# A change to a kernel

A Trainium2 kernel in Tile for eight cores. Each change is traced through the code before it is run; then its result is given, and at the end why.

## The inputs

From the reference program:

~~~python
kernel_name = 'mk_recurrent_d1_jaxref_r8_9c4b99'
~~~

The reference program's inputs, by name, type and shape, before any split over the cores:

~~~text
L0_attn_u: bfloat16 [2, 1024, 512]
L0_attn_Lambda_ri: bfloat16 [64, 2]
L0_attn_p_ri: bfloat16 [64, 2]
L0_attn_q_ri: bfloat16 [64, 2]
L0_attn_Vc_ri: bfloat16 [64, 64, 2]
L0_attn_Ct_ri: bfloat16 [1, 64, 2]
L0_attn_Bp: bfloat16 [64, 1]
L0_attn_D: bfloat16 [1]
L0_attn_log_step: bfloat16 [1]
L0_ffn_w1: bfloat16 [1376, 512]
L0_ffn_w3: bfloat16 [1376, 512]
L0_ffn_w2: bfloat16 [512, 1376]
L0_ffn_lora_A1: bfloat16 [16, 512]
L0_ffn_lora_B1: bfloat16 [1376, 16]
L0_ffn_lora_A3: bfloat16 [16, 512]
L0_ffn_lora_B3: bfloat16 [1376, 16]
L0_ffn_lora_A2: bfloat16 [16, 1376]
L0_ffn_lora_B2: bfloat16 [512, 16]
~~~

## The kernel

This version passes the check below.

~~~python
import math
import ml_dtypes
import numpy as np
import concourse.bass as bass
import concourse.tile as tile
from concourse import mybir
from concourse.libnrt import (
    PhysicalAddress,
    get_dma_mask_from_physical,
    logical_to_physical_core_id,
)
F32 = mybir.dt.float32
BF16 = mybir.dt.bfloat16
ALU = mybir.AluOpType
ACTF = mybir.ActivationFunctionType
AX = mybir.AxisListType
ENG = mybir.EngineType
DIM, HID, R, NST, L = 512, 1376, 16, 64, 512
U32 = mybir.dt.uint32
SEG = 172
NWARM = 9
GROUP = [list(range(8))]
def input_shard_spec():
    return {"L0_attn_u": ("core_a", ("core_b", "hbm"), None)}
def _tables():
    l = np.arange(L)
    al = np.pi * l / L
    c, sn = np.cos(al), np.sin(al)
    c[L // 2] = 0.0
    cs = np.stack([c, sn]).reshape(2, 2, L // 2).transpose(1, 0, 2)
    cs = np.repeat(cs.reshape(2, L), 64, axis=0).astype(np.float32)
    r = np.arange(128)[:, None, None]
    u = np.arange(4)[None, ::-1, None]
    k = np.arange(4)[None, None, :]
    w = np.exp(1j * np.pi * (128 * k + r) / L) * np.exp(1j * np.pi * k * u / 2)
    w = w * np.exp(2j * np.pi * r * u / L) / L
    wre = np.stack([w.real, -w.imag], axis=-1)
    wim = np.stack([w.imag, w.real], axis=-1)
    wz = np.concatenate([wre, wim], axis=1).reshape(128, 64)
    cr = np.cos(np.pi * (128 * np.arange(4)[None, :] + np.arange(128)[:, None]) / L)
    ph = 2 * np.pi * np.arange(128)[:, None] * np.arange(128)[None, ::-1] / 128
    two = np.zeros((128, 128))
    two[0:64] = np.tile(np.eye(64), (1, 2))
    tab = np.concatenate([cr, wz, two], axis=1).astype(np.float32)
    dft = np.concatenate([np.cos(ph), -np.sin(ph)], axis=1).astype(np.float32)
    return tuple(np.ascontiguousarray(a) for a in (tab, dft, cs))
def kernel(tc: tile.TileContext, ins: dict, outs: list) -> None:
    nc = tc.nc
    V, S, G, PE = nc.vector, nc.scalar, nc.gpsimd, nc.tensor
    x_d = ins["L0_attn_u"][0]
    out_d = outs[0].rearrange("b t d -> (b t) d")
    w1, w3, w2 = ins["L0_ffn_w1"], ins["L0_ffn_w3"], ins["L0_ffn_w2"]
    eye = np.eye(128)
    tab_n, dft_n, cs_n = _tables()
    tab_d = nc.inline_tensor(np.concatenate([tab_n, cs_n, dft_n], axis=1), name="tab_r")
    id_d = nc.inline_tensor(
        np.concatenate([eye, eye[::-1]], axis=1).astype(ml_dtypes.bfloat16), name="tab_id"
    )
    kpad = nc.dram_tensor("kpad", [1, 128 + L], BF16)
    with (
        tc.sbuf_pool(name="keep", bufs=1) as kp,
        tc.sbuf_pool(name="work", bufs=3) as wk,
        tc.psum_pool(name="ph", bufs=2) as ph,
        tc.psum_pool(name="po", bufs=1) as po,
        tc.psum_pool(name="pt", bufs=2) as pt,
    ):
        def dap(t, off, ap):
            v = t[tuple([slice(0, 1)] + [slice(None)] * (len(t.shape) - 1))]
            return bass.AP(tensor=v.tensor, offset=v.offset + off, ap=ap)
        x = kp.tile([128, 2, DIM], BF16, name="x")
        idj = kp.tile([128, 256], BF16, name="idj")
        ident = idj[:, 0:128]
        x1 = [kp.tile([128, 8, 256], BF16, name=f"x1_{t}") for t in range(2)]
        x1.append(kp.tile([128, 4, 256], BF16, name="x1_2"))
        x3 = [kp.tile([128, 8, 256], BF16, name=f"x3_{t}") for t in range(2)]
        x3.append(kp.tile([128, 4, 256], BF16, name="x3_2"))
        xr = kp.tile([128, 4, 256], BF16, name="xr")
        x2 = kp.tile([128, 17, 348], BF16, name="x2")
        aa = kp.tile([128, DIM], BF16, name="aa")
        bs = [kp.tile([32, 4, 2, 4, R], BF16, name=f"bs{i}") for i in range(2)]
        bl = [kp.tile([44, 8, R], BF16, name=f"bl{i}") for i in range(2)]
        bb = kp.tile([32, 5, 4, 2, 2, 32], BF16, name="bb")
        br = kp.tile([64, 8, 2, 2, 32], BF16, name="br")
        b2 = kp.tile([128, 4, R], BF16, name="b2")
        prm = kp.tile([NST, 4, 2], BF16, name="prm")
        vc = kp.tile([NST, NST, 2], BF16, name="vc")
        bp = kp.tile([NST, NST], BF16, name="bp")
        ls = kp.tile([NST, 1], BF16, name="ls")
        dsk = kp.tile([1, 1], BF16, name="dsk")
        tabs = kp.tile([128, 196 + L + 256], F32, name="tabs")
        tab, cs, dft = tabs[:, 0:196], tabs[:, 196 : 196 + L], tabs[:, 196 + L :]
        def ldw(eng, xt, w, t):
            for n in range(2):
                for a2 in range(2):
                    p = 64 * n + 32 * a2
                    if t < 2:
                        src = dap(w, (2 * t + n) * DIM + 256 * a2,
                                  [[4 * DIM, 32], [SEG * DIM, 8], [1, 256]])
                    else:
                        src = dap(w, (SEG * n + 128) * DIM + 256 * a2,
                                  [[DIM, 32], [2 * SEG * DIM, 4], [1, 256]])
                    eng.dma_start(out=xt[p : p + 32], in_=src)
        def late(i):
            G.dma_start(
                out=bl[i][:], in_=dap(ins[LB[i]], 128 * R, [[R, 44], [SEG * R, 8], [1, R]])
            )
        LB = ("L0_ffn_lora_B1", "L0_ffn_lora_B3")
        mh = kp.tile([128, 1], F32, name="mh")
        zer = kp.tile([128, 1], F32, name="zer")
        wz = kp.tile([128, 512], BF16, name="wz")
        zro = kp.tile([1, 128], BF16, name="zro")
        xn = kp.tile([128, 2, DIM], BF16, name="xn")
        xnT = [kp.tile([128, 4, 256], BF16, name=f"xnT{i}") for i in range(2)]
        xnS = kp.tile([128, 4, 256], BF16, name="xnS")
        low = kp.tile([128, 256], BF16, name="low")
        lowt = kp.tile([128, 256], F32, name="lowt")
        mk2 = kp.tile([128, 2], F32, name="mk2")
        aT = kp.tile([128, 4, 128], BF16, name="aT")
        bT = kp.tile([128, 2, 6, 128], BF16, name="bT")
        gT = kp.tile([128, 6, 2, 256], BF16, name="gT")
        y1 = [kp.tile([128, 4, 4, 32, 2], BF16, name=f"y1_{t}") for t in range(5)]
        y3 = [kp.tile([128, 4, 4, 32, 2], BF16, name=f"y3_{t}") for t in range(5)]
        yr = kp.tile([128, 4, 4, 32, 2], BF16, name="yr")
        y2f = kp.tile([128, 2, 2, 17, 32, 2], BF16, name="y2f")
        y2b = kp.tile([128, 3, 17, 32], BF16, name="y2b")
        b2x = kp.tile([128, 4, 4, 32], BF16, name="b2x")
        b2T = kp.tile([128, DIM], BF16, name="b2T")
        s_sb = kp.tile([128, L], BF16, name="s_sb")
        low2 = kp.tile([128, 256], BF16, name="low2")
        opp = po.tile([128, 2, 2, 256], F32, name="opp")
        ops = [opp[:, t].rearrange("p a b -> p (a b)") for t in range(2)]
        order = tc.manual_schedule()
        order.__enter__()
        nc.sync.dma_start(out=x[:, 0, :], in_=x_d[0:128, :])
        S.dma_start(out=x[:, 1, :], in_=x_d[128:256, :])
        nc.sync.dma_start(out=idj[:], in_=id_d[:, :])
        V.memset(zer[:], 0.0)
        V.memset(wz[:], 0.0)
        V.memset(mh[:], -0.5)
        V.memset(mk2[:], 0.0)
        for i in range(2):
            for n in range(2):
                V.memset(mk2[64 * n + 32 * i : 64 * n + 32 * i + 32, i : i + 1], 2.0)
        V.memset(aa[0:64], 0.0)
        V.memset(bb[:], 0.0)
        SY = nc.sync
        ldw(SY, x1[0], w1, 0)
        ldw(SY, x3[0], w3, 0)
        for i, nm in enumerate(("L0_ffn_lora_A1", "L0_ffn_lora_A3")):
            SY.dma_start(out=aa[32 * i : 32 * i + R, :], in_=ins[nm][:, :])
        for i in range(2):
            SY.dma_start(
                out=bs[i][:].rearrange("j a n t r -> j (a n) (t r)"),
                in_=dap(ins[LB[i]], 0, [[4 * R, 32], [SEG * R, 8], [1, 4 * R]]),
            )
        ldw(SY, x1[1], w1, 1)
        SY.dma_start(out=tabs[:], in_=tab_d[:, :])
        ldw(SY, x3[1], w3, 1)
        def ldp(i, nm):
            G.dma_start(out=prm[:, i, :], in_=dap(ins["L0_attn_" + nm], 0, [[2, NST], [1, 2]]))
        G.dma_start(out=bp[:], in_=dap(ins["L0_attn_Bp"], 0, [[0, NST], [1, NST]]))
        G.dma_start(out=vc[:], in_=ins["L0_attn_Vc_ri"][:, :, :])
        ldp(1, "p_ri")
        ldp(2, "Ct_ri")
        S.activation(out=zro[:], in_=wz[0:1, 0:128], func=ACTF.Silu)
        S.copy(out=xr[:].rearrange("p a d -> p (a d)")[:, 0:512], in_=wz[:])
        S.copy(out=xr[:].rearrange("p a d -> p (a d)")[:, 512:1024], in_=wz[:])
        S.copy(out=bT[:, :, 5], in_=wz[:, 0:256].rearrange("p (i c) -> p i c", i=2))
        S.copy(out=x2[:, 16, 0:348], in_=wz[:, 0:348])
        brf = br[:].rearrange("p a b c d -> p (a b c d)")
        for h in range(2):
            S.copy(out=brf[:, 512 * h : 512 * h + 512], in_=wz[0:64, :])
        S.copy(out=x2[:, 0:16, 344:348], in_=wz[:, 0:64].rearrange("p (a d) -> p a d", d=4))
        def ld2(a):
            SY.dma_start(
                out=x2[32 * a : 32 * a + 32, 0:16, 0:344],
                in_=w2[:, 344 * a : 344 * (a + 1)].rearrange("(b j) o -> j b o", j=32),
            )
        ld2(0)
        ldw(SY, x1[2], w1, 2)
        ld2(1)
        ldw(SY, x3[2], w3, 2)
        ld2(2)
        ld2(3)
        for i, w in enumerate((w1, w3)):
            for a2 in range(2):
                for n in range(2):
                    p = 64 * i + 32 * a2 + 16 * n
                    SY.dma_start(
                        out=xr[p : p + 12],
                        in_=dap(w, (SEG * n + 160) * DIM + 256 * a2,
                                [[DIM, 12], [2 * SEG * DIM, 4], [1, 256]]),
                    )
        def warm(k, n):
            for i in range(k):
                PE.matmul(ops[0][:, 0:n], lhsT=wz[:, 0:128], rhs=wz[:, 0:n], start=True, stop=True)
        warm(8, 512)
        mvs, rss, ves = [], [], []
        for t in range(2):
            mvs.append(wk.tile([128, 2], F32, name="mv"))
            rss.append(wk.tile([128, 1], F32, name="rs"))
            ves.append(wk.tile([128, 1], F32, name="ve"))
        def stats(t):
            st = wk.tile([128, 6], F32, name="st")
            V.bn_stats(out=st[:], in_=x[:, t, :])
            return st
        def rstd(t, st):
            V.bn_aggr(out=mvs[t][:], in_=st[:])
            V.tensor_scalar_add(out=ves[t][:], in0=mvs[t][:, 1:2], scalar1=1e-5)
            G.tensor_tensor(out=rss[t][:], in0=ves[t][:], in1=mh[:], op=ALU.pow)
        def norm(t):
            V.tensor_scalar(
                out=xn[:, t, :], in0=x[:, t, :], scalar1=mvs[t][:, 0:1], scalar2=rss[t][:],
                op0=ALU.subtract, op1=ALU.mult,
            )
        rstd(0, stats(0))
        ldp(3, "q_ri")
        st1 = stats(1)
        norm(0)
        rstd(1, st1)
        norm(1)
        def flip(y, xt):
            V.transpose(
                y[:].rearrange("p q a j e -> p q a (j e)").bitcast(U32),
                xt.bitcast(U32).rearrange("p a (i q) -> p q a i", q=4),
            )
        def fl(y, xs, u):
            flip(y[u], xs[u // 2][:, slice(u % 2, 8, 2) if u < 4 else slice(0, 4), :])
        ldp(0, "Lambda_ri")
        G.dma_start(out=ls[:], in_=dap(ins["L0_attn_log_step"], 0, [[0, NST], [1, 1]]))
        T2 = [slice(0, 128), slice(128, 256)]
        FT = slice(0, 256)
        tps = []
        for t in range(2):
            for h in range(2):
                pool, nm = (ph, "hp") if t and h else (pt, "tp")
                tp = pool.tile([128, 4, 128], BF16, name=nm)
                tps.append(tp)
                for k in range(4):
                    for n in range(2):
                        PE.transpose(
                            tp[64 * n : 64 * n + 64, k, :], xn[:, t, 4 * h + k : DIM : 8], ident
                        )
            for h in range(2):
                S.copy(out=xnT[h][:, :, T2[t]], in_=tps[2 * t + h][:])
        fl(y1, x1, 0)
        fl(y3, x3, 0)
        s4 = S4(nc, kp, pt, prm, vc, bp, ls, dsk, cs, tab, dft, kpad, idj[:, 128:256])
        s4.vb()
        S.copy(out=aa[64:128], in_=aa[0:64])
        fl(y1, x1, 1)
        fl(y3, x3, 1)
        s4.params()
        for i in range(2):
            for n in range(2):
                V.tensor_copy(
                    out=bb[:, 0:4, :, n, i, 0:R],
                    in_=bs[i][:].rearrange("j a v (h n) r -> j n (v h) a r", n=2)[:, n],
                )
        def mk_aT():
            ap = pt.tile([128, 4, 128], BF16, name="tp")
            for k in range(4):
                for n in range(2):
                    PE.transpose(ap[64 * n : 64 * n + 64, k, :], aa[:, 4 * n + k : DIM : 8], ident)
            S.copy(out=aT[:], in_=ap[:])
        def mk_bT():
            tp = pt.tile([128, 4, 128], BF16, name="tp")
            for g in range(4):
                for a in range(4):
                    PE.transpose(
                        tp[:, g, 32 * a : 32 * a + 32],
                        bb[:, g, a].rearrange("j n i r -> j (n i r)"), idj[0:32, 0:32],
                    )
            for i in range(2):
                S.mul(out=bT[:, i, 0:4], in_=tp[:], mul=mk2[:, i : i + 1])
        def mk_bT2():
            tp = pt.tile([128, 128], BF16, name="tp")
            tr = pt.tile([128, 128], BF16, name="tp")
            for a in range(4):
                PE.transpose(
                    tp[:, 32 * a : 32 * a + 32],
                    bb[:, 4, a].rearrange("j n i r -> j (n i r)"), idj[0:32, 0:32],
                )
            for m in range(8):
                PE.transpose(
                    tr[:, 16 * m : 16 * m + 12],
                    br[32:44, m].rearrange("j n i r -> j (n i r)"), idj[32:44, 32:44],
                )
            for i in range(2):
                S.mul(out=bT[:, i, 4], in_=tp[:], mul=mk2[:, i : i + 1])
                S.mul(
                    out=bT[:, i, 5].rearrange("p (m j) -> p m j", j=16)[:, :, 0:12],
                    in_=tr[:].rearrange("p (m j) -> p m j", j=16)[:, :, 0:12],
                    mul=mk2[:, i : i + 1],
                )
        def mk_low():
            lps = [opp[:, n, 0] for n in range(2)]
            for k in range(4):
                for n in range(2):
                    q = slice(64 * n, 64 * n + 64)
                    PE.matmul(
                        lps[n], lhsT=aT[q, k, :], rhs=xnT[n][q, k, :], start=k == 0, stop=k == 3,
                        tile_position=(64 * n, 0),
                    )
            S.copy(out=lowt[:], in_=lps[0])
            return lambda: V.tensor_tensor(out=low[:], in0=lps[1], in1=lowt[:], op=ALU.add)
        def main(hp, y, i, ts=FT, st=None):
            st = i == 0 if st is None else st
            for k in range(8):
                for n in range(2):
                    q = slice(64 * n, 64 * n + 64)
                    PE.matmul(
                        hp[:, n, i, ts], lhsT=y[q, k // 2, :, :, k % 2].rearrange("p a j -> p (a j)"),
                        rhs=xnT[k // 4][q, k % 4, ts], start=k == 0 and st, stop=False, tile_position=(64 * n, 0),
                        skip_group_check=True,
                    )
        def lora(hp, g, n, i, m, ts):
            p = slice(64 * n, 64 * n + 64)
            PE.matmul(
                hp[:, n, m, ts], lhsT=bT[p, i, 2 * (g % 2) + g // 2 if g < 4 else g, :], rhs=low[p, ts], start=False, stop=True,
                tile_position=(64 * n, 0), skip_group_check=True,
            )
        def acts(hp, u, ts, e):
            sg = wk.tile([128, 2, 256], BF16, name="sg")
            h3 = wk.tile([128, 2, 256], BF16, name="h3")
            if u < 5:
                S.activation(out=sg[:, :, ts], in_=hp[:, :, 0, ts], func=ACTF.Silu)
                S.copy(out=h3[:, :, ts], in_=hp[:, :, 1, ts])
                return lambda: e.tensor_tensor(
                    out=gT[:, u, :, ts], in0=h3[:, :, ts], in1=sg[:, :, ts], op=ALU.mult
                )
            S.activation(out=sg[:, 0, ts], in_=hp[:, 0, 0, ts], func=ACTF.Silu)
            return lambda: V.tensor_tensor(
                out=gT[:, 5, 0, ts], in0=hp[:, 1, 0, ts], in1=sg[:, 0, ts], op=ALU.mult
            )
        hps = {}
        def loras(u, ts=FT, e=V):
            hp = hps[u]
            if u < 5:
                for i in range(2):
                    for n in range(2):
                        lora(hp, u, n, i, i, ts)
            else:
                for n in range(2):
                    lora(hp, u, n, n, 0, ts)
            return acts(hp, u, ts, e)
        def new(u):
            hps[u] = opp if u == 2 else ph.tile([128, 2, 2, 256], F32, name="hp")
        def xns(t):
            tp = pt.tile([128, 4, 128], BF16, name="tp")
            for k in range(4):
                PE.transpose(tp[:, k, :], xn[:, t, 128 * k : 128 * k + 128], ident)
            S.copy(out=xnS[:, :, t * 128 : (t + 1) * 128], in_=tp[:])
        new(0)
        main(hps[0], y1[0], 0, T2[0])
        main(hps[0], y3[0], 1, T2[0])
        main(hps[0], y1[0], 0, T2[1], False)
        main(hps[0], y3[0], 1, T2[1])
        mk_aT()
        mk_bT()
        new(1)
        main(hps[1], y1[1], 0)
        mlow = mk_low()
        def w2c(g, n):
            if g < 4:
                return y2f[:, g % 2, g // 2, :, :, n]
            return y2b[:, n if g == 4 else 2]
        chunks = [(g, n) for g in range(5) for n in range(2)] + [(5, 0)]
        pieces = [(0, 0, 256), (0, 256, 512), (1, 0, 256), (1, 256, 512)]
        fin = [kp.tile([128, c1 - c0], BF16, name=f"fin{i}") for i, (t, c0, c1) in enumerate(pieces)]
        def conv(t):
            spt = pt.tile([128, L], F32, name="tp")
            for m in range(4):
                PE.matmul(
                    spt[:, 128 * m :], lhsT=xnS[:, m, T2[t]],
                    rhs=s4.hrev[:, L - 1 : 128 * m - 1 if m else None : -1],
                    start=m == 0, stop=m == 3, skip_group_check=True,
                )
            return spt
        def down_low(l2, i0, i1):
            for i in range(i0, i1):
                g, n = chunks[i]
                q = 32 * (i % 4)
                PE.matmul(
                    l2[q : q + 32, :], lhsT=w2c(g, n)[:, 16, :], rhs=gT[:, g, n],
                    start=i < 4, stop=i > 6, tile_position=(0, q),
                )
        def bank(pc):
            return opp[:, pc, 0] if pc < 2 else hps[pc + 4][:, 0, 0]
        def dmain(pc, i0, i1):
            t, c0, c1 = pieces[pc]
            for i in range(i0, i1):
                g, n = chunks[i]
                PE.matmul(
                    bank(pc), lhsT=gT[:, g, n, T2[t]],
                    rhs=w2c(g, n)[:, c0 // 32 : c1 // 32, :], start=i == 0, stop=False,
                )
        def dlow(pc):
            t, c0, c1 = pieces[pc]
            PE.matmul(bank(pc), lhsT=low2[:, T2[t]], rhs=b2T[:, c0:c1], start=False, stop=True)
        def down(pc, sv):
            t, c0, c1 = pieces[pc]
            op = bank(pc)
            sg2 = wk.tile([128, DIM], BF16, name="sg2")
            n = c1 - c0
            S.activation(out=sg2[:, 0:n], in_=op, func=ACTF.Silu)
            pr = wk.tile([128, DIM], BF16, name="pr")
            def tail():
                V.tensor_tensor(
                    out=pr[:, 0:n], in0=sg2[:, 0:n], in1=sv[:, c0:c1], op=ALU.mult
                )
                V.tensor_tensor(out=fin[pc][:], in0=pr[:, 0:n], in1=x[:, t, c0:c1], op=ALU.add)
            return tail
        xf = x2[:].bitcast(U32)
        def flip2(v, k):
            V.transpose(
                y2f[:, v, k].rearrange("p b j e -> p b (j e)").bitcast(U32),
                xf[:, :, 86 * v + k : 86 * v + k + 64 : 2],
            )
        fl(y1, x1, 2)
        fl(y1, x1, 3)
        mlow()
        fl(y3, x3, 2)
        s4.replicate()
        main(hps[1], y3[1], 1)
        s4.grid_a()
        s4.grid_f()
        s4.square()
        fl(y3, x3, 3)
        m0 = loras(0)
        m1 = loras(1, e=G)
        s4.grid_b()
        s4.grid_c()
        m0()
        fl(y1, x1, 4)
        fl(y3, x3, 4)
        G.dma_start(out=dsk[:], in_=dap(ins["L0_attn_D"], 0, [[1, 1], [1, 1]]))
        for i in range(2):
            late(i)
        for a in range(4):
            G.dma_start(
                out=x2[32 * a : 32 * a + R, 16, 0:344],
                in_=ins["L0_ffn_lora_A2"][:, 344 * a : 344 * (a + 1)],
            )
        G.dma_start(out=b2[:], in_=ins["L0_ffn_lora_B2"].rearrange("(p k) r -> p k r", k=4))
        for i in range(2):
            G.tensor_copy(
                out=bb[:, 4, :, :, i, 0:R], in_=bl[i][0:32].rearrange("j (a n) r -> j a n r", n=2)
            )
            G.tensor_copy(out=br[32:44, :, i, i, 0:R], in_=bl[i][32:44])
        G.dma_start(out=kpad[0:1, L : L + 128], in_=zro[:])
        s4.skip()
        m1()
        new(2)
        main(hps[2], y1[2], 0)
        main(hps[2], y3[2], 1)
        m2 = loras(2, e=G)
        m2()
        new(3)
        main(hps[3], y1[3], 0)
        mk_bT2()
        main(hps[3], y3[3], 1)
        m3 = loras(3, e=G)
        m3()
        s4.kernel_a()
        G.memset(b2x[:], 0.0)
        G.tensor_scalar(
            out=b2x[:, :, :, 0:R], in0=b2[:].unsqueeze(2).broadcast_to([128, 4, 4, R]),
            scalar1=2.0, scalar2=None, op0=ALU.mult,
        )
        flip2(0, 0)
        s4.evac()
        s4.chain()
        flip2(1, 0)
        flip(yr, xr[:])
        new(4)
        main(hps[4], y1[4], 0)
        xns(0)
        main(hps[4], y3[4], 1)
        xns(1)
        s4.kernel_b()
        m4 = loras(4)
        new(5)
        main(hps[5], yr, 0)
        m5 = loras(5)
        dmain(0, 0, 4)
        dmain(1, 0, 4)
        flip2(0, 1)
        flip2(1, 1)
        for n in range(2):
            V.transpose(y2b[:, n], x2[:, :, SEG * n + 128 : SEG * n + 160])
        m4()
        rem = x2[:, :, 160:176]
        aps = [list(d) for d in rem.ap]
        V.transpose(
            y2b[:, 2].rearrange("p b (n s) -> p b n s", n=2),
            bass.AP(tensor=rem.tensor, offset=rem.offset, ap=aps[:2] + [[SEG, 2]] + aps[2:]),
        )
        m5()
        tp = pt.tile([128, 4, 128], BF16, name="tp")
        for k in range(4):
            PE.transpose(tp[:, k, :], b2x[:, k].rearrange("p c r -> p (c r)"), ident)
        S.copy(out=b2T[:].rearrange("p (f k) -> p k f", k=4), in_=tp[:])
        new(6)
        new(7)
        l2 = hps[6][:, 1, 0]
        dmain(0, 4, 8)
        dmain(1, 4, 8)
        down_low(l2, 0, 11)
        V.tensor_copy(out=low2[:], in_=l2)
        dmain(0, 8, 11)
        dmain(1, 8, 11)
        dlow(0)
        dlow(1)
        sp0 = conv(0)
        sp1 = conv(1)
        for t in [down(0, sp0), down(1, sp0)]:
            t()
        S.copy(out=s_sb[:], in_=sp1[:])
        for pc in (2, 3):
            dmain(pc, 0, 11)
            dlow(pc)
            down(pc, s_sb)()
        order.__exit__(None, None, None)
        res = [kp.tile([128, 8, c1 - c0], BF16, name=f"res{i}") for i, (t, c0, c1) in enumerate(pieces)]
        shared = [r[:] for r in res]
        with tc.collective(replica_groups=GROUP, shared_outs=shared, sems=len(pieces)) as cc:
            for arm in tc.SwitchCoreId([ENG.Pool, ENG.SP]):
                rank = arm.logical % 8
                base = arm.logical - rank
                phys = [
                    logical_to_physical_core_id(base + r, arm.node_id_4, trn_type="TRN2")
                    for r in range(8)
                ]
                masks = [get_dma_mask_from_physical(phys[r], phys[0]) for r in range(8)]
                if rank == 0:
                    cc.wait_entry_barrier(synchronizes=shared)
                    ov = out_d.rearrange("(r t p) d -> t p r d", t=2, p=128)
                    for i, (t, c0, c1) in enumerate(pieces):
                        nc.sync.dma_start(out=ov[t][:, 0, c0:c1], in_=fin[i][:])
                        n = sum(bin(masks[r]).count("1") for r in range(1, 8))
                        cc.wait_inc(cc.sems[i], n, acquire=[res[i][:]])
                        nc.sync.dma_start(out=ov[t][:, 1:8, c0:c1], in_=res[i][:, 1:8, :])
                else:
                    pa = PhysicalAddress.from_phys(phys[0], node_id=arm.node_id_4)
                    for i in range(len(pieces)):
                        cc.remote_dma(
                            res[i][:, rank, :], fin[i][:], remote_sem=cc.sems[i],
                            pid=pa.pnc, routing_id=pa.rid, dma_engine_mask=masks[rank],
                        )
class S4:
    def __init__(self, nc, kp, pt, prm, vc, bp, ls, dsk, cst, tab, dft, kpad, anti):
        self.__dict__.update(
            nc=nc, kp=kp, pt=pt, prm=prm, vc=vc, bp=bp, ls=ls, dsk=dsk, cst=cst, tab=tab,
            dft=dft, kpad=kpad, anti=anti,
        )
    def vb(self):
        nc, kp = self.nc, self.kp
        T = self.T = kp.tile([NST, 2, 2], F32, name="s4T")
        vb = kp.tile([NST, 2, NST], F32, name="vb")
        nc.vector.tensor_tensor(
            out=vb[:], in0=self.vc[:].rearrange("p m c -> p c m"),
            in1=self.bp[:].unsqueeze(1).broadcast_to([NST, 2, NST]), op=ALU.mult,
        )
        nc.vector.reduce_sum(out=T[:, 0, :], in_=vb[:], axis=AX.X)
    def params(self):
        nc, kp = self.nc, self.kp
        V, G, S = nc.vector, nc.gpsimd, nc.scalar
        one = kp.tile([NST, 1], F32, name="c_e")
        G.memset(one[:], math.e)
        par = self.par = kp.tile([NST, 27], F32, name="par")
        nls = kp.tile([NST, 1], F32, name="nls")
        sig = par[:, 26:27]
        pf = kp.tile([NST, 4, 2], F32, name="pf")
        T = self.T
        Q = kp.tile([NST, 2, 2], F32, name="s4Q")
        G.tensor_copy(out=pf[:], in_=self.prm[:])
        G.tensor_copy(out=T[:, 1, :], in_=pf[:, 1, :])
        G.tensor_scalar(out=nls[:], in0=self.ls[:], scalar1=-1.0, scalar2=None, op0=ALU.mult)
        G.tensor_tensor(out=sig, in0=one[:], in1=nls[:], op=ALU.pow)
        G.tensor_scalar(out=sig, in0=sig, scalar1=2.0, scalar2=None, op0=ALU.mult)
        G.tensor_scalar(out=par[:, 24:25], in0=pf[:, 0, 0:1], scalar1=-1.0, scalar2=None, op0=ALU.mult)
        G.tensor_copy(out=par[:, 25:26], in_=pf[:, 0, 1:2])
        G.tensor_copy(out=Q[:, :, 0], in_=T[:, :, 1])
        G.tensor_scalar(out=Q[:, :, 1], in0=T[:, :, 0], scalar1=-1.0, scalar2=None, op0=ALU.mult)
        pv = par[:, 0:12].rearrange("p (j i c) -> p j i c", j=2, i=3)
        vf = pv[:, :, 0:2, :]
        ma = kp.tile([NST, 2, 2, 2], F32, name="ma")
        mb = kp.tile([NST, 2, 2, 2], F32, name="mb")
        for m, src, c in ((ma, T, 0), (mb, Q, 1)):
            G.tensor_tensor(
                out=m[:], in0=src[:].unsqueeze(1).broadcast_to([NST, 2, 2, 2]),
                in1=pf[:, 2:4, c : c + 1].unsqueeze(3).broadcast_to([NST, 2, 2, 2]), op=ALU.mult,
            )
        G.tensor_tensor(out=vf, in0=ma[:], in1=mb[:], op=ALU.add)
        def neg(o, i):
            G.tensor_scalar(out=o, in0=i, scalar1=-1.0, scalar2=None, op0=ALU.mult)
        neg(pv[:, 0, 2, 0:1], pv[:, 0, 1, 1:2])
        G.tensor_copy(out=pv[:, 0, 2, 1:2], in_=pv[:, 0, 1, 0:1])
        G.tensor_copy(out=pv[:, 1, 2, 0:1], in_=pv[:, 1, 0, 1:2])
        neg(pv[:, 1, 2, 1:2], pv[:, 1, 0, 0:1])
        vff = par[:, 0:12].rearrange("p (a c) -> p a c", c=2)
        vef = par[:, 12:24].rearrange("p (a c) -> p a c", c=2)
        G.tensor_copy(out=vef[:, :, 0], in_=vff[:, :, 1])
        neg(vef[:, :, 1], vff[:, :, 0])
    def skip(self):
        G = self.nc.gpsimd
        self.dz = self.kp.tile([1, 4], BF16, name="dz")
        G.memset(self.dz[:], 0.0)
        G.tensor_copy(out=self.dz[:, 3:4], in_=self.dsk[:])
    def replicate(self):
        nc, kp = self.nc, self.kp
        pps = self.pt.tile([128, 27], F32, name="tp")
        nc.tensor.matmul(
            pps[:], lhsT=self.tab[0:64, 68:196], rhs=self.par[:], start=True, stop=True
        )
        self.pr2 = kp.tile([128, 27], F32, name="pr2")
        nc.scalar.copy(out=self.pr2[:], in_=pps[:])
    def grid_a(self):
        nc, kp, pr2 = self.nc, self.kp, self.pr2
        V, G, S = nc.vector, nc.gpsimd, nc.scalar
        H = L // 2
        C, Sn = self.cst[:, 0:H], self.cst[:, H:L]
        fe = self.fe = kp.tile([128, 2, H], F32, name="fe")
        sq = kp.tile([128, 2, H], F32, name="sq")
        t1 = kp.tile([128, H], F32, name="t1")
        t2 = kp.tile([128, H], F32, name="t2")
        S.mul(out=t1[:], in_=C, mul=pr2[:, 25:26])
        S.mul(out=t2[:], in_=Sn, mul=pr2[:, 26:27])
        self.grid_f = lambda: V.tensor_tensor(out=fe[:, 1], in0=t2[:], in1=t1[:], op=ALU.subtract)
        S.mul(out=fe[:, 0], in_=C, mul=pr2[:, 24:25])
        self.sq = sq
    def square(self):
        fe, sq, S = self.fe, self.sq, self.nc.scalar
        S.activation(out=sq[:], in_=fe[:], func=ACTF.Square)
    def grid_b(self):
        nc, kp, sq = self.nc, self.kp, self.sq
        d2 = self.d2 = kp.tile([128, L // 2], F32, name="d2")
        nc.vector.tensor_tensor(out=d2[:], in0=sq[:, 0], in1=sq[:, 1], op=ALU.add)
        nc.vector.reciprocal(out=d2[:], in_=d2[:])
    def grid_c(self):
        nc, kp = self.nc, self.kp
        H = L // 2
        ge = self.ge = kp.tile([128, 2, H], F32, name="ge")
        nc.vector.tensor_tensor(
            out=ge[:], in0=self.fe[:], in1=self.d2[:].unsqueeze(1).broadcast_to([128, 2, H]),
            op=ALU.mult,
        )
    def kernel_a(self):
        nc, kp, pt, tab = self.nc, self.kp, self.pt, self.tab
        V, G, PE, S = nc.vector, nc.gpsimd, nc.tensor, nc.scalar
        self.kkp = []
        for c in range(4):
            if c % 2 == 0:
                kkp = pt.tile([128, 2, 12], F32, name="tp")
                self.kkp.append(kkp)
            p = slice(64 * (c // 2), 64 * (c // 2) + 64)
            q = 128 * (c % 2)
            for j in range(2):
                PE.matmul(
                    kkp[:, c % 2, :], lhsT=self.ge[p, j, q : q + 128],
                    rhs=self.pr2[p, 12 * j : 12 * j + 12], start=j == 0, stop=j == 1,
                    tile_position=(64 * (c // 2), 0),
                )
    def evac(self):
        kk = self.kk = self.kp.tile([128, 4, 6, 2], F32, name="kk")
        for h in range(2):
            self.nc.vector.tensor_copy(
                out=kk[:, 2 * h : 2 * h + 2].rearrange("p a b c -> p a (b c)"), in_=self.kkp[h][:]
            )
    def chain(self):
        nc, kp, tab, kk = self.nc, self.kp, self.tab, self.kk
        V = nc.vector
        cr = tab[:, 0:4]
        def tl(n, shape=(128, 4, 2)):
            return kp.tile(list(shape), F32, name=n)
        def bc(ap):
            return ap.unsqueeze(2).broadcast_to([128, 4, 2])
        den, dsq, rm = tl("den"), tl("dsq"), tl("rm", (128, 4))
        V.tensor_tensor(out=den[:], in0=kk[:, :, 4, :], in1=bc(cr), op=ALU.mult)
        m = tl("mm", (128, 4, 2, 2, 2))
        for i, k in enumerate((3, 5)):
            V.tensor_tensor(
                out=m[:, :, i], in0=kk[:, :, 1:3, :],
                in1=kk[:, :, k, :].unsqueeze(3).broadcast_to([128, 4, 2, 2]), op=ALU.mult,
            )
        V.tensor_scalar_add(out=den[:, :, 0], in0=den[:, :, 0], scalar1=1.0)
        p4 = tl("p4", (128, 4, 2, 2))
        V.tensor_tensor(out=p4[:], in0=m[:, :, :, 0, :], in1=m[:, :, :, 1, :], op=ALU.add)
        V.tensor_tensor(out=dsq[:], in0=den[:], in1=den[:], op=ALU.mult)
        nm = tl("nm", (128, 4, 2, 2))
        V.tensor_tensor(
            out=nm[:], in0=p4[:], in1=den[:].unsqueeze(3).broadcast_to([128, 4, 2, 2]), op=ALU.mult
        )
        V.tensor_tensor(out=rm[:], in0=dsq[:, :, 0], in1=dsq[:, :, 1], op=ALU.add)
        A = tl("at")
        V.tensor_tensor(out=A[:], in0=nm[:, :, 0], in1=nm[:, :, 1], op=ALU.add)
        V.reciprocal(out=rm[:], in_=rm[:])
        V.tensor_tensor(out=rm[:], in0=rm[:], in1=cr, op=ALU.mult)
        V.tensor_tensor(out=A[:], in0=A[:], in1=bc(rm[:]), op=ALU.mult)
        V.tensor_tensor(out=A[:], in0=kk[:, :, 0, :], in1=A[:], op=ALU.subtract)
        zp = tl("zp", (128, 8, 8))
        V.tensor_tensor(
            out=zp[:], in0=tab[:, 4:68].rearrange("p (a b) -> p a b", a=8),
            in1=A[:].rearrange("p a b -> p (a b)").unsqueeze(1).broadcast_to([128, 8, 8]),
            op=ALU.mult,
        )
        self.z = kp.tile([128, 8], F32, name="z")
        V.reduce_sum(out=self.z[:], in_=zp[:], axis=AX.X)
    def kernel_b(self):
        nc, kp, pt, tab = self.nc, self.kp, self.pt, self.tab
        V, PE, S = nc.vector, nc.tensor, nc.scalar
        z = self.z
        kps = pt.tile([128, 4], F32, name="tp")
        PE.matmul(kps[:], lhsT=self.dft[:, 0:128], rhs=z[:, 0:4], start=True, stop=False)
        PE.matmul(kps[:], lhsT=self.dft[:, 128:256], rhs=z[:, 4:8], start=False, stop=False)
        PE.matmul(kps[:], lhsT=self.anti[0:1, :], rhs=self.dz[:], start=False, stop=True)
        kbf = kp.tile([128, 4], BF16, name="kbf")
        V.tensor_copy(out=kbf[:], in_=kps[:])
        kpad = self.kpad
        nc.sync.dma_start(out=kpad[0, 0:L].rearrange("(p u) -> p u", u=4), in_=kbf[:])
        base = kpad[0:1, :]
        rd = bass.AP(tensor=base.tensor, offset=base.offset, ap=[[1, 128], [1, L]])
        self.hrev = kp.tile([128, L], BF16, name="hrev")
        nc.sync.dma_start(out=self.hrev[:], in_=rd)
~~~

## The check

Each version is built for the chip and then run in the instruction-level simulator with its race detector on. The run must end, and the outputs must be finite and agree with the reference within bounds. A version can fail by a data race, a semaphore race, a deadlock, NaN or inf, wrong values, a read of memory that it has not written, or a refusal by the build. The simulator fills memory that was never written with NaN and refuses most reads of bytes that still belong to an earlier tile. Tile gives a tile its slot at its first write; tiles of one tag take their slots in the order in which the code first writes them, while other ready work may be reordered; a deadlock over slots is found when the kernel is built.

## Change 1, to the kernel above

~~~diff
--- before.py
+++ after.py
@@ -206,8 +206,8 @@
             return st
         def rstd(t, st):
             V.bn_aggr(out=mvs[t][:], in_=st[:])
-            V.tensor_scalar_add(out=ves[t][:], in0=mvs[t][:, 1:2], scalar1=1e-5)
-            G.tensor_tensor(out=rss[t][:], in0=ves[t][:], in1=mh[:], op=ALU.pow)
+            G.tensor_scalar(out=rss[t][:], in0=mvs[t][:, 1:2], scalar1=1e-5, scalar2=-0.5, op0=ALU.add, op1=ALU.pow)
+            pass
         def norm(t):
             V.tensor_scalar(
                 out=xn[:, t, :], in0=x[:, t, :], scalar1=mvs[t][:, 0:1], scalar2=rss[t][:],
~~~

### Trace

1. The diff has one hunk, inside `rstd(t, st)`. It removes `V.tensor_scalar_add(out=ves[t][:], in0=mvs[t][:, 1:2], scalar1=1e-5)` and the GpSimd `tensor_tensor` with `op=ALU.pow` that read `ves[t]` and `mh`. It adds one GpSimd `tensor_scalar` from `mvs[t][:, 1:2]` to `rss[t][:]`, with `scalar1=1e-5`, `scalar2=-0.5`, `op0=ALU.add`, `op1=ALU.pow`, then `pass`. Buffers touched: `mvs`, `ves`, `rss` (pool `wk`, tags "mv", "ve", "rs", bufs=3) and `mh`. No PSUM bank, explicit semaphore or index changes.

2. Arithmetic. Before: ve = var + 1e-5 on VectorE in fp32, then ve ** mh with mh = -0.5 from `V.memset(mh[:], -0.5)`. After: (var + 1e-5) ** -0.5. Does operand order of pow survive? In `tensor_scalar` the stream value is the left operand: `norm` uses `op0=ALU.subtract` with the mean as `scalar1` to form x - mean, and the same order gives (var + eps) ** (-0.5). For var = 1.0 both give about 0.999995. The base is at least 1e-5, because a variance is not negative, so pow yields at most about 316 and no NaN.

3. Operand legality. `mvs[t]` and `rss[t]` are F32 SBUF tiles, [128, 2] and [128, 1]; the input slice is [128, 1] at a 4-byte offset, aligned for fp32. GpSimd may not touch PSUM; neither operand is there. GpSimd already runs `tensor_scalar` with `scalar1=2.0, scalar2=None` and runs `ALU.pow` in `tensor_tensor`, in this function and in `sig`. Is a two-op tensor_scalar with pow as the second op accepted on this engine? Two ops in one `tensor_scalar` appear in `norm`, on VectorE. The Trainium skill does not say that GpSimd is limited to one op, nor does it list pow for op1. Both constants are floats, matching the fp32 immediate form. The printed lines give the instruction form on GpSimd, the pow operation on GpSimd and the two-op form of the instruction; the combination is a small residual risk of a build refusal.

4. Who writes `mvs[t][:, 1:2]` before the read? `V.bn_aggr(out=mvs[t][:], in_=st[:])` fills both columns, mean and variance. The new reader is on Pool, so the edge is now V to Pool directly on `mvs`, where before it was V to Pool through `ves`. Tile tracks read-after-write through tile access history and emits the wait. `manual_schedule` fixes order; the kernel already relies on generated cross-engine waits there, as with `rss` from G to `norm` on V. That covers the new pair too.

5. Later writes to `mvs`: could a rewrite of the slot race the Pool read? "mv" is allocated twice against three buffers, and each tile is written once by `bn_aggr`. No tile reuses either slot, so there is no write-after-read hazard.

6. `ves` tiles are still created with `ves.append(wk.tile([128, 1], F32, name="ve"))` but are never written or read. Does that cost or block a slot? A slot is taken at first write; none comes, so neither tile claims a slot. Tag "ve" had two allocations against three buffers, so nothing waited for its release. A release for a tile with no accessors would depend on nothing.

7. `mh` is written by `V.memset(mh[:], -0.5)` and now has no reader. `zer` is already in exactly that state: written by memset and nowhere read in the passing kernel. So a dead written tile is tolerated by the build.

8. Queue order. Sequence on V: bn_stats 0, bn_aggr 0, bn_stats 1, norm 0 (waits for Pool's rss[0]), bn_aggr 1, norm 1. On Pool: rstd 0, `ldp(3, ...)`, rstd 1, `ldp(0, ...)`. Pool's first op waits on bn_aggr 0, which waits on the load of `x[:, 0, :]` and nothing from Pool. Pool's second waits on bn_aggr 1, behind norm 0, which waits only on Pool's first. The chain runs forward with no cycle.

9. Precision inside the fused op: does an intermediate round to bf16? Input and output are F32, and the page on GPSIMD in the Trainium skill says the ordinary elementwise path computes in fp32. The 1e-5 addition therefore keeps its old precision, and `xn` is rounded to BF16 afterwards anyway.

10. Weighing: the riskiest new access is Pool's read of `mvs[t][:, 1:2]`, closed by `bn_aggr` writing all of `mvs[t][:]` and the tracked dependency. The remaining doubt is the build's acceptance of add followed by pow in one GpSimd `tensor_scalar`, against which no printed line speaks. The forecast is a pass.

Verdict before the run: it passes the check (chance of passing: 90 in 100).

### Result

The version was refused by the build.

~~~text
AssertionError: tensor_scalar on nc.gpsimd: op0=add and op1=pow must each be one of bypass, add, subtract, mult, max, min, is_equal, is_gt, is_ge, is_le, is_lt, the Pool engine's TENSOR_SCALAR op set (neuron-cc: NCC_IXCG966 "Instruction engine check failed (Pool)"; a bit-vector op pair is a Vector-engine-only form there, NCC_IBIR766). not_equal and the bit-vector ops run on nc.vector.tensor_scalar; divide, pow, mod and abs_max on neither engine's tensor_scalar
~~~

## Trying a fix

The message refuses a `tensor_scalar` on `nc.gpsimd` with `op0=add` and `op1=pow`. Its list for the Pool engine contains add but not pow, and its last clause says that pow runs on neither engine's `tensor_scalar`. Only the line that the change put into `rstd` has this pair; the other printed Pool `tensor_scalar` calls use `ALU.mult` alone. Step 3 had the combination as a doubt, but the operation itself is at fault. The repair has to take pow out of `tensor_scalar`. Moving the line to VectorE would not help. Pool's `tensor_tensor` already runs pow in `sig`, and `mh` still holds -0.5, so pow returns to that form. The add is legal on Pool and stays there, writing `ves[t]`, so VectorE remains free of it.

~~~diff
--- before.py
+++ after.py
@@ -207,6 +207,6 @@
         def rstd(t, st):
             V.bn_aggr(out=mvs[t][:], in_=st[:])
-            G.tensor_scalar(out=rss[t][:], in0=mvs[t][:, 1:2], scalar1=1e-5, scalar2=-0.5, op0=ALU.add, op1=ALU.pow)
-            pass
+            G.tensor_scalar(out=ves[t][:], in0=mvs[t][:, 1:2], scalar1=1e-5, scalar2=None, op0=ALU.add)
+            G.tensor_tensor(out=rss[t][:], in0=ves[t][:], in1=mh[:], op=ALU.pow)
         def norm(t):
             V.tensor_scalar(
~~~

The add is in the listed Pool set and uses the one-op form with `scalar2=None` that the kernel already builds; the pow line is the one that passed before. Two `ves` tiles against three buffers leave no slot to wait for. The new Pool-to-Pool edge through `ves[t]` stays on the same partitions and is tracked by Tile, and Pool waits only on `bn_aggr`, as before. The values stay fp32, so little risk remains. Chance of passing: 96 in 100.

The patched version passed the check.

The pass confirms that the build takes a one-op add on Pool's `tensor_scalar` before pow in `tensor_tensor`; the patched version was not run on a chip. The patch cures the fault for the check and keeps the add off VectorE, but gives up the single instruction and uses `ves` and `mh` again. "Pool waits only on `bn_aggr`, as before" is false of the first kernel, where Pool's pow waited for `V.tensor_scalar_add`, and pow also reads `mh`.

## Why change 1 failed

The rule concerns the instruction form on an engine, not the power operation: each operation of a `tensor_scalar` has to belong to the set that the engine's form of it accepts. It is a rule of the build, stated in its message, so neither the data nor the schedule plays a part. Before the change, the exponent came as a tensor filled by `V.memset(mh[:], -0.5)`, which kept pow out of that form.

On a chip. The build refuses this version, so no program exists and nothing reaches a chip.

The trace in hindsight. Step 3 went wrong. It put the right question, "Is a two-op tensor_scalar with pow as the second op accepted on this engine?", then assembled an answer from separate facts: two ops in `norm` on VectorE, one-op `tensor_scalar` on GpSimd, and pow in `tensor_tensor`. That assumes an operation legal in one instruction form is legal in another. That the trace had found no limit was then taken as a sign of acceptance, and the refusal was rated a small residual risk.

Printed code held a hint. Every pow in the first kernel, in `rstd` and in `sig`, is a GpSimd `tensor_tensor` with a tile of constants: `mh`, filled with -0.5, as the exponent, and `one`, filled with `math.e`, as the base. No `tensor_scalar` there uses pow; those on GpSimd use `ALU.mult` alone. This suggests that the scalar form was unavailable but does not prove it; the exact list appears only in the message.

Step 10 repeated the doubt but ranked the read of `mvs` as the riskiest access and forecast a pass. That read from Pool stays in the patched version, which passed, so steps 4 and 5 hold. What steps 6 and 7 say of an unwritten `ves` and an unread `mh` was not run, since the patch uses both again.

To carry over. When a change fuses operations into a `tensor_scalar`, check each of `op0` and `op1` against what that instruction accepts on that engine; pow in a GpSimd `tensor_tensor` does not license it there. A constant tile used as an exponent may be a hint that the scalar form is refused.
